# A change to a kernel

A Trainium2 kernel in raw Bass. Each change is traced through the code before it is run; then its result is given, and at the end why.

## The kernel

This version passes the check below.

~~~python
from contextlib import ExitStack
import numpy as np
import concourse.bass as bass
from concourse import mybir
P = 128
QUAD = 32
TILES_PER_PAIR = 2
CHUNK = 4
GROUP = 4
GROUPS_PER_UNIT = 16
def dlrm_tower(nc, table, dense, ids, W1, b1, W2, b2, W3, out):
    fp32, int32 = mybir.dt.float32, mybir.dt.int32
    ALU, ACT = mybir.AluOpType, mybir.ActivationFunctionType
    B, F = ids.shape
    D = dense.shape[1]
    N1, N2 = W2.shape
    V = F + 1
    KT = -(-F // 4)
    last_rows = (F - 4 * (KT - 1)) * QUAD
    PAIRS = B // (P * TILES_PER_PAIR)
    NS = P * TILES_PER_PAIR
    UNITS = P // (GROUP * GROUPS_PER_UNIT)
    CHUNKS = -(-V // CHUNK)
    C1, C2 = N1 // P, N2 // P
    first_pair_row = D + F
    last_dense_row = first_pair_row + F * (F - 1) // 2
    DMA = 16
    evacs = [(CHUNKS + 1) // 2, CHUNKS // 2]
    with ExitStack() as ctx:
        def sb(name, shape, dt=fp32):
            return ctx.enter_context(nc.sbuf_tensor(name, shape, dt))
        def sem(name):
            return ctx.enter_context(nc.semaphore(name))
        ids_sb = sb("ids_sb", [P, TILES_PER_PAIR, F], int32)
        rows = sb("rows", [P, TILES_PER_PAIR, V, D])
        vecs_t = sb("vecs_t", [D, TILES_PER_PAIR, P, QUAD])
        dense_t = sb("dense_t", [D, NS])
        dots = sb("dots", [P, KT, NS])
        h1 = sb("h1", [P, C1, NS])
        h2 = sb("h2", [P, C2, NS])
        y = sb("y", [1, B])
        w_dots = sb("w_dots", [P, KT, N1])
        w_dense = sb("w_dense", [D, 2, N1])
        w2 = sb("w2", [P, C1, N2])
        w3 = sb("w3", [P, C2])
        bias1 = sb("bias1", [P, C1])
        bias2 = sb("bias2", [P, C2])
        ident = sb("ident", [P, P])
        chunk_ps = [ctx.enter_context(nc.psum_tensor(f"chunk_ps{b}", [P, CHUNK, P], fp32)) for b in range(2)]
        gram_ps = ctx.enter_context(nc.psum_tensor("gram_ps", [P, GROUPS_PER_UNIT, P], fp32))
        mlp_ps = [ctx.enter_context(nc.psum_tensor(f"mlp_ps{b}", [P, 2, NS], fp32)) for b in range(2)]
        ids_landed = [sem(f"ids_landed{h}") for h in range(TILES_PER_PAIR)]
        dense_landed = [sem(f"dense_landed{h}") for h in range(TILES_PER_PAIR)]
        rows_landed = [sem(f"rows_landed{h}") for h in range(TILES_PER_PAIR)]
        gathers_begun = sem("gathers_begun")
        weights_landed = sem("weights_landed")
        w_dots_zeroed = sem("w_dots_zeroed")
        w_dense_landed = sem("w_dense_landed")
        w_dense_summed = sem("w_dense_summed")
        ident_zeroed = sem("ident_zeroed")
        ident_ready = sem("ident_ready")
        pads_zeroed = sem("pads_zeroed")
        transposed = [sem(f"transposed{b}") for b in range(2)]
        chunk_moved = [sem(f"chunk_moved{b}") for b in range(2)]
        gram_ready = sem("gram_ready")
        dots_moved = [sem(f"dots_moved{e}") for e in range(2)]
        layer1_ready = [sem(f"layer1_ready{b}") for b in range(2)]
        h1_ready = [sem(f"h1_ready{b}") for b in range(2)]
        layer2_ready = [sem(f"layer2_ready{b}") for b in range(2)]
        h2_ready = [sem(f"h2_ready{b}") for b in range(2)]
        y_ps_ready = sem("y_ps_ready")
        y_moved = sem("y_moved")
        out_written = sem("out_written")
        ids_of = ids.rearrange("(i h p) f -> i h p f", h=TILES_PER_PAIR, p=P)
        dense_of = dense.rearrange("(i h p) d -> i h p d", h=TILES_PER_PAIR, p=P)
        def slot_used(i, h):
            return (i * TILES_PER_PAIR + h - TILES_PER_PAIR + 1) * evacs[0]
        def move_chunk(engine_copy, b, c, h):
            n = min(CHUNK, V - CHUNK * c)
            if c == CHUNKS - 1:
                engine_copy(dense_t[:, h * P:(h + 1) * P], chunk_ps[b][:, n - 1, :])
            return engine_copy(vecs_t[:, h, :, CHUNK * c:CHUNK * c + n].rearrange("d s v -> d v s"),
                               chunk_ps[b][:, 0:n, :])
        def move_dots(engine_copy, blocks, h, u):
            at = h * P + u * GROUP * GROUPS_PER_UNIT
            for s in blocks:
                for q in range(4):
                    n = len(range(q, F, 4))
                    last = engine_copy(
                        dots[q * QUAD:(q + 1) * QUAD, 0:n, at + s:at + GROUP * GROUPS_PER_UNIT:GROUP]
                        .rearrange("f k g -> f g k"),
                        gram_ps[s * QUAD:(s + 1) * QUAD, :, s * F + q:(s + 1) * F:4])
            return last
        block = ctx.enter_context(nc.Block())
        @block.sync
        def _(sp):
            for h in range(TILES_PER_PAIR):
                sp.dma_start(ids_sb[:, h, :], ids_of[0, h]).then_inc(ids_landed[h], DMA)
                sp.dma_start(rows[:, h, F, :], dense_of[0, h]).then_inc(dense_landed[h], DMA)
            with sp.Fori(1, PAIRS) as i:
                for h in range(TILES_PER_PAIR):
                    sp.wait_ge(rows_landed[h], i * (F * DMA))
                    sp.dma_start(ids_sb[:, h, :], ids_of[bass.ds(i, 1), h].rearrange("o p f -> (o p) f")).then_inc(ids_landed[h], DMA)
                    sp.wait_ge(transposed[0], slot_used(i, h))
                    sp.dma_start(rows[:, h, F, :], dense_of[bass.ds(i, 1), h].rearrange("o p d -> (o p) d")).then_inc(dense_landed[h], DMA)
            sp.wait_ge(y_moved, PAIRS)
            sp.dma_start(out.rearrange("b o -> o b"), y[:], allow_slow_non_contiguous=True).then_inc(out_written, DMA)
            sp.wait_ge(out_written, DMA)
        @block.gpsimd
        def _(pool):
            nc.gpsimd.memset(ident[:], 0.0).then_inc(ident_zeroed, 1)
            pool.wait_ge(ident_zeroed, 1)
            nc.gpsimd.affine_select(out=ident[:], in_=ident[:], compare_op=ALU.not_equal, fill=1.0,
                                    base=0, pattern=[[-1, P]], channel_multiplier=1).then_inc(ident_ready, 1)
            def gather(h):
                for f in range(F):
                    nc.gpsimd.indirect_dma_start(
                        out=rows[:, h, f, :], out_offset=None, in_=table[f],
                        in_offset=bass.IndirectOffsetOnAxis(ap=ids_sb[:, h, f:f + 1], axis=0),
                    ).then_inc(rows_landed[h], DMA)
            for h in range(TILES_PER_PAIR):
                pool.wait_ge(ids_landed[h], DMA)
                gather(h)
            with pool.Fori(1, PAIRS) as i:
                for h in range(TILES_PER_PAIR):
                    pool.wait_ge(ids_landed[h], (i + 1) * DMA)
                    pool.wait_ge(transposed[0], slot_used(i, h))
                    pool.sem_inc(gathers_begun, 1)
                    gather(h)
        @block.scalar
        def _(act):
            def copy(out_ap, in_ap):
                return nc.scalar.activation(out_ap, in_ap, ACT.Copy)
            act.dma_start(w_dense[:, 0, :], W1[0:D, :]).then_inc(w_dense_landed, DMA)
            act.dma_start(w_dense[:, 1, :], W1[last_dense_row:last_dense_row + D, :]).then_inc(w_dense_landed, DMA)
            act.dma_start(w2[:], W2.rearrange("(c p) n -> p c n", p=P)).then_inc(weights_landed, DMA)
            act.dma_start(w3[:], W3.rearrange("(c p) o -> p (c o)", p=P), allow_slow_non_contiguous=True).then_inc(weights_landed, DMA)
            act.dma_start(bias1[:], b1.rearrange("(c p) -> p c", p=P), allow_slow_non_contiguous=True).then_inc(weights_landed, DMA)
            act.dma_start(bias2[:], b2.rearrange("(c p) -> p c", p=P), allow_slow_non_contiguous=True).then_inc(weights_landed, DMA)
            act.wait_ge(w_dots_zeroed, 1)
            row = first_pair_row
            for g in range(F - 1):
                at, n = (g % 4) * QUAD, F - 1 - g
                act.dma_start(w_dots[at + g + 1:at + F, g // 4, :], W1[row:row + n, :]).then_inc(weights_landed, DMA)
                row += n
            for q in range(4):
                at, n = q * QUAD + F, len(range(q, F, 4))
                act.dma_start(w_dots[at:at + 1, 0:n, :],
                              W1[D + q:D + F:4, :].rearrange("(o k) n -> o k n", o=1)).then_inc(weights_landed, DMA)
            with act.Fori(0, PAIRS) as i:
                for h in range(TILES_PER_PAIR):
                    for c in range(1, CHUNKS, 2):
                        act.wait_ge(transposed[1], (i * TILES_PER_PAIR + h) * evacs[1] + c // 2 + 1)
                        move_chunk(copy, 1, c, h).then_inc(chunk_moved[1], 1)
                    for u in range(UNITS):
                        act.wait_ge(gram_ready, (i * TILES_PER_PAIR + h) * UNITS + u + 1)
                        move_dots(copy, (2, 3), h, u).then_inc(dots_moved[1], 1)
                act.wait_ge(layer1_ready[1], i + 1)
                for c in range(2, 4):
                    last = nc.scalar.activation(h1[:, c, :], mlp_ps[1][:, c - 2, :], ACT.Relu, bias=bias1[:, c:c + 1])
                last.then_inc(h1_ready[1], 1)
                act.wait_ge(layer2_ready[1], i + 1)
                nc.scalar.activation(h2[:, 1, :], mlp_ps[1][:, 0, :], ACT.Relu, bias=bias2[:, 1:2]).then_inc(h2_ready[1], 1)
        @block.vector
        def _(dve):
            nc.vector.memset(w_dots[:], 0.0).then_inc(w_dots_zeroed, 1)
            nc.vector.memset(vecs_t[:, :, :, V:QUAD], 0.0).then_inc(pads_zeroed, 1)
            dve.wait_ge(w_dense_landed, 2 * DMA)
            nc.vector.tensor_tensor(w_dense[:, 0, :], w_dense[:, 0, :], w_dense[:, 1, :], ALU.add).then_inc(w_dense_summed, 1)
            dve.wait_ge(weights_landed, (4 + F - 1 + 4) * DMA)
            with dve.Fori(0, PAIRS) as i:
                for h in range(TILES_PER_PAIR):
                    for c in range(0, CHUNKS, 2):
                        dve.wait_ge(transposed[0], (i * TILES_PER_PAIR + h) * evacs[0] + c // 2 + 1)
                        move_chunk(nc.vector.tensor_copy, 0, c, h).then_inc(chunk_moved[0], 1)
                    for u in range(UNITS):
                        dve.wait_ge(gram_ready, (i * TILES_PER_PAIR + h) * UNITS + u + 1)
                        move_dots(nc.vector.tensor_copy, (0, 1), h, u).then_inc(dots_moved[0], 1)
                dve.wait_ge(layer1_ready[0], i + 1)
                for c in range(2):
                    last = nc.vector.tensor_scalar(h1[:, c, :], mlp_ps[0][:, c, :], bias1[:, c:c + 1], 0.0, ALU.add, ALU.max)
                last.then_inc(h1_ready[0], 1)
                dve.wait_ge(layer2_ready[0], i + 1)
                nc.vector.tensor_scalar(h2[:, 0, :], mlp_ps[0][:, 0, :], bias2[:, 0:1], 0.0, ALU.add, ALU.max).then_inc(h2_ready[0], 1)
                dve.wait_ge(y_ps_ready, i + 1)
                nc.vector.tensor_scalar(y[:, bass.ds(i * NS, NS)], mlp_ps[0][0:1, 1, :], 1.0, None, ALU.mult).then_inc(y_moved, 1)
        @block.tensor
        def _(pe):
            pe.wait_ge(ident_ready, 1)
            pe.wait_ge(pads_zeroed, 1)
            pe.wait_ge(w_dense_summed, 1)
            pe.wait_ge(weights_landed, (4 + F - 1 + 4) * DMA)
            with pe.Fori(0, PAIRS) as i:
                for h in range(TILES_PER_PAIR):
                    tile = i * TILES_PER_PAIR + h
                    pe.wait_ge(rows_landed[h], (i + 1) * (F * DMA))
                    pe.wait_ge(dense_landed[h], (i + 1) * DMA)
                    for c in range(CHUNKS):
                        b = c % 2
                        if c >= 2:
                            pe.wait_ge(chunk_moved[b], tile * evacs[b] + c // 2)
                        for v in range(CHUNK * c, min(V, CHUNK * (c + 1))):
                            last = nc.tensor.transpose(chunk_ps[b][:, v - CHUNK * c, :], rows[:, h, v, :], ident[:])
                        last.then_inc(transposed[b], 1)
                    for b in range(2):
                        pe.wait_ge(chunk_moved[b], tile * evacs[b] + evacs[b])
                    for u in range(UNITS):
                        if (h, u) != (0, 0):
                            for e in range(2):
                                pe.wait_ge(dots_moved[e], tile * UNITS + u)
                        for n in range(GROUPS_PER_UNIT):
                            at = (u * GROUPS_PER_UNIT + n) * GROUP
                            last = nc.tensor.matmul(
                                gram_ps[:, n, 0:GROUP * F].rearrange("p (s g) -> p s g", s=GROUP),
                                vecs_t[:, h, at:at + GROUP, :].rearrange("d s v -> d (s v)"),
                                vecs_t[:, h, at:at + GROUP, 0:F], start=True, stop=True)
                        last.then_inc(gram_ready, 1)
                for e in range(2):
                    pe.wait_ge(dots_moved[e], (i + 1) * (TILES_PER_PAIR * UNITS))
                for c in range(C1):
                    to, cols = mlp_ps[c // 2][:, c % 2, :], slice(c * P, (c + 1) * P)
                    nc.tensor.matmul(to, w_dense[:, 0, cols], dense_t[:], start=True, stop=False)
                    for k in range(KT):
                        n = last_rows if k == KT - 1 else P
                        last = nc.tensor.matmul(to, w_dots[0:n, k, cols], dots[0:n, k, :], start=False, stop=(k == KT - 1))
                    if c % 2:
                        last.then_inc(layer1_ready[c // 2], 1)
                for b in range(2):
                    pe.wait_ge(h1_ready[b], i + 1)
                for m in range(C2):
                    for c in range(C1):
                        last = nc.tensor.matmul(mlp_ps[m][:, 0, :], w2[:, c, m * P:(m + 1) * P], h1[:, c, :],
                                                start=(c == 0), stop=(c == C1 - 1))
                    last.then_inc(layer2_ready[m], 1)
                for b in range(2):
                    pe.wait_ge(h2_ready[b], i + 1)
                for m in range(C2):
                    last = nc.tensor.matmul(mlp_ps[0][0:1, 1, :], w3[:, m:m + 1], h2[:, m, :],
                                            start=(m == 0), stop=(m == C2 - 1))
                last.then_inc(y_ps_ready, 1)
def kernel(**inputs):
    import concourse.bacc as bacc
    from concourse.bass_utils import run_bass_kernel_spmd
    nc = bacc.Bacc("TRN2", target_bir_lowering=False, num_devices=1)
    arrays, aps = {}, {}
    for name, a in inputs.items():
        a = np.ascontiguousarray(a)
        arrays[f"in_{name}"] = a
        aps[name] = nc.dram_tensor(f"in_{name}", a.shape, mybir.dt.from_np(a.dtype), kind="ExternalInput").ap()
    B, F = inputs["ids"].shape
    out = nc.dram_tensor("out_y", (B, 1), mybir.dt.float32, kind="ExternalOutput").ap()
    dlrm_tower(nc, [aps[f"tbl_{f}"] for f in range(F)], aps["r_dense_features"], aps["ids"],
               aps["W_top1"], aps["b_top1"], aps["W_top2"], aps["b_top2"], aps["W_top3"], out)
    return run_bass_kernel_spmd(nc, [arrays], core_ids=[0]).results[0]["out_y"]
~~~

## The check

Each version is built for the chip and then run in the instruction-level simulator with its race detector on. The run must end, and the outputs must be finite and agree with the reference within bounds. A version can fail by a data race, a semaphore race, a deadlock, NaN or inf, wrong values, a read of memory that it has not written, or a refusal by the build. The simulator fills memory that was never written with NaN and refuses most reads of bytes that still belong to an earlier tile.

## Change 1, to the kernel above

~~~diff
--- before.py
+++ after.py
@@ -4,12 +4,23 @@
 from concourse import mybir
 P = 128
 QUAD = 32
-TILES_PER_PAIR = 2
+TILES = 2
 CHUNK = 4
 GROUP = 4
 GROUPS_PER_UNIT = 16
-def dlrm_tower(nc, table, dense, ids, W1, b1, W2, b2, W3, out):
-    fp32, int32 = mybir.dt.float32, mybir.dt.int32
+ROWS_AT_MOST = 1024
+ON_CHIP = (9, 14, 15, 16, 24, 25)
+DMA = 16
+def runs_of(vectors):
+    runs = []
+    for n, v in enumerate(vectors):
+        if runs and v == runs[-1][0] + runs[-1][1]:
+            runs[-1][1] += 1
+        else:
+            runs.append([v, 1, n])
+    return runs
+def dlrm_tower(nc, table, dense, ids, ids_t, W1, b1, W2, b2, W3, out):
+    fp32, fp32r, int32 = mybir.dt.float32, mybir.dt.float32r, mybir.dt.int32
     ALU, ACT = mybir.AluOpType, mybir.ActivationFunctionType
     B, F = ids.shape
     D = dense.shape[1]
@@ -17,23 +28,44 @@
     V = F + 1
     KT = -(-F // 4)
     last_rows = (F - 4 * (KT - 1)) * QUAD
-    PAIRS = B // (P * TILES_PER_PAIR)
-    NS = P * TILES_PER_PAIR
+    NS = P * TILES
+    PAIRS = B // NS
     UNITS = P // (GROUP * GROUPS_PER_UNIT)
-    CHUNKS = -(-V // CHUNK)
     C1, C2 = N1 // P, N2 // P
     first_pair_row = D + F
     last_dense_row = first_pair_row + F * (F - 1) // 2
-    DMA = 16
-    evacs = [(CHUNKS + 1) // 2, CHUNKS // 2]
+    WEIGHT_DMAS = 4 + (F - 1) + 4
+    gathered = [f for f in range(F) if f not in ON_CHIP]
+    sources = gathered + [F]
+    G, X = len(gathered), len(ON_CHIP)
+    TR = table[ON_CHIP[0]].shape[0]
+    M = ROWS_AT_MOST // P
+    TP = TR // M
+    assert all(table[f].shape[0] == TR for f in ON_CHIP) and TP * M == TR
+    chunks = [[0, 1, 2, 3], [4, 5, 6, 7], [10, 11, 12, 13], [17, 18, 19, 20], [21, 22, 23], [8, F]]
+    CHUNKS = len(chunks)
+    assert sorted(sum(chunks, [])) == sources and CHUNKS == X
+    fills = [(kind, n) for n in range(X) for kind in ("table", "tile 0")] + [("tile 1", n) for n in range(CHUNKS)]
+    PER_BANK = len(fills) // 2
+    assert len(fills) % 2 == 0
+    DOT_BLOCKS = {0: (0,), 1: (1, 2, 3)}
+    def fill_no(kind, n):
+        at = fills.index((kind, n))
+        return at % 2, at // 2
     with ExitStack() as ctx:
         def sb(name, shape, dt=fp32):
             return ctx.enter_context(nc.sbuf_tensor(name, shape, dt))
         def sem(name):
             return ctx.enter_context(nc.semaphore(name))
-        ids_sb = sb("ids_sb", [P, TILES_PER_PAIR, F], int32)
-        rows = sb("rows", [P, TILES_PER_PAIR, V, D])
-        vecs_t = sb("vecs_t", [D, TILES_PER_PAIR, P, QUAD])
+        ids_sb = sb("ids_sb", [P, TILES, F], int32)
+        ids_wide = sb("ids_wide", [TP, X, NS], int32)
+        row_id = sb("row_id", [TP, M], int32)
+        onehot = sb("onehot", [TP, 2, M, NS], fp32r)
+        table_hi = sb("table_hi", [TP, X, M, D], fp32r)
+        table_lo = sb("table_lo", [TP, X, M, D], fp32r)
+        rows = sb("rows", [P, TILES, len(sources), D])
+        vecs_hi = sb("vecs_hi", [D, NS, QUAD], fp32r)
+        vecs_lo = sb("vecs_lo", [D, NS, QUAD], fp32r)
         dense_t = sb("dense_t", [D, NS])
         dots = sb("dots", [P, KT, NS])
         h1 = sb("h1", [P, C1, NS])
@@ -46,22 +78,32 @@
         bias1 = sb("bias1", [P, C1])
         bias2 = sb("bias2", [P, C2])
         ident = sb("ident", [P, P])
-        chunk_ps = [ctx.enter_context(nc.psum_tensor(f"chunk_ps{b}", [P, CHUNK, P], fp32)) for b in range(2)]
+        staging = [dots[0:TP, 0:M * D // NS, :], h1[0:TP, 0:M * D // NS, :]]
+        fill_ps = [ctx.enter_context(nc.psum_tensor(f"fill_ps{b}", [P, CHUNK * P], fp32)) for b in range(2)]
         gram_ps = ctx.enter_context(nc.psum_tensor("gram_ps", [P, GROUPS_PER_UNIT, P], fp32))
         mlp_ps = [ctx.enter_context(nc.psum_tensor(f"mlp_ps{b}", [P, 2, NS], fp32)) for b in range(2)]
-        ids_landed = [sem(f"ids_landed{h}") for h in range(TILES_PER_PAIR)]
-        dense_landed = [sem(f"dense_landed{h}") for h in range(TILES_PER_PAIR)]
-        rows_landed = [sem(f"rows_landed{h}") for h in range(TILES_PER_PAIR)]
+        by_vector = [fill_ps[b][:].rearrange("d (v s) -> d v s", s=P) for b in range(2)]
+        by_part = [fill_ps[b][:].rearrange("d (a s) -> d a s", s=NS) for b in range(2)]
+        ids_landed = [sem(f"ids_landed{h}") for h in range(TILES)]
+        dense_landed = [sem(f"dense_landed{h}") for h in range(TILES)]
+        rows_landed = [sem(f"rows_landed{h}") for h in range(TILES)]
         gathers_begun = sem("gathers_begun")
+        ids_wide_landed = sem("ids_wide_landed")
+        table_landed = [sem(f"table_landed{s}") for s in range(2)]
+        table_hi_ready = sem("table_hi_ready")
+        table_lo_ready = sem("table_lo_ready")
         weights_landed = sem("weights_landed")
         w_dots_zeroed = sem("w_dots_zeroed")
         w_dense_landed = sem("w_dense_landed")
         w_dense_summed = sem("w_dense_summed")
         ident_zeroed = sem("ident_zeroed")
         ident_ready = sem("ident_ready")
+        row_id_ready = sem("row_id_ready")
         pads_zeroed = sem("pads_zeroed")
-        transposed = [sem(f"transposed{b}") for b in range(2)]
-        chunk_moved = [sem(f"chunk_moved{b}") for b in range(2)]
+        onehot_ready = sem("onehot_ready")
+        filled = [sem(f"filled{b}") for b in range(2)]
+        hi_moved = [sem(f"hi_moved{b}") for b in range(2)]
+        lo_moved = [sem(f"lo_moved{b}") for b in range(2)]
         gram_ready = sem("gram_ready")
         dots_moved = [sem(f"dots_moved{e}") for e in range(2)]
         layer1_ready = [sem(f"layer1_ready{b}") for b in range(2)]
@@ -71,22 +113,23 @@
         y_ps_ready = sem("y_ps_ready")
         y_moved = sem("y_moved")
         out_written = sem("out_written")
-        ids_of = ids.rearrange("(i h p) f -> i h p f", h=TILES_PER_PAIR, p=P)
-        dense_of = dense.rearrange("(i h p) d -> i h p d", h=TILES_PER_PAIR, p=P)
-        def slot_used(i, h):
-            return (i * TILES_PER_PAIR + h - TILES_PER_PAIR + 1) * evacs[0]
-        def move_chunk(engine_copy, b, c, h):
-            n = min(CHUNK, V - CHUNK * c)
-            if c == CHUNKS - 1:
-                engine_copy(dense_t[:, h * P:(h + 1) * P], chunk_ps[b][:, n - 1, :])
-            return engine_copy(vecs_t[:, h, :, CHUNK * c:CHUNK * c + n].rearrange("d s v -> d v s"),
-                               chunk_ps[b][:, 0:n, :])
-        def move_dots(engine_copy, blocks, h, u):
+        ids_of = ids.rearrange("(i h p) f -> i h p f", h=TILES, p=P)
+        dense_of = dense.rearrange("(i h p) d -> i h p d", h=TILES, p=P)
+        def moves_of(kind, n):
+            b, _ = fill_no(kind, n)
+            if kind == "table":
+                f = ON_CHIP[n]
+                return [(None, lambda vecs: vecs[:, :, f])]
+            h = int(kind[-1])
+            return [(by_vector[b][:, at:at + m, :],
+                     lambda vecs, f=f, m=m: vecs[:, h * P:(h + 1) * P, f:f + m].rearrange("d s v -> d v s"))
+                    for f, m, at in runs_of(chunks[n])]
+        def move_dots(copy, blocks, h, u):
             at = h * P + u * GROUP * GROUPS_PER_UNIT
             for s in blocks:
                 for q in range(4):
                     n = len(range(q, F, 4))
-                    last = engine_copy(
+                    last = copy(
                         dots[q * QUAD:(q + 1) * QUAD, 0:n, at + s:at + GROUP * GROUPS_PER_UNIT:GROUP]
                         .rearrange("f k g -> f g k"),
                         gram_ps[s * QUAD:(s + 1) * QUAD, :, s * F + q:(s + 1) * F:4])
@@ -94,15 +137,41 @@
         block = ctx.enter_context(nc.Block())
         @block.sync
         def _(sp):
-            for h in range(TILES_PER_PAIR):
+            for h in range(TILES):
                 sp.dma_start(ids_sb[:, h, :], ids_of[0, h]).then_inc(ids_landed[h], DMA)
-                sp.dma_start(rows[:, h, F, :], dense_of[0, h]).then_inc(dense_landed[h], DMA)
+            sp.dma_start(ids_wide[:], ids_t[:, 0:NS].partition_broadcast(TP)).then_inc(ids_wide_landed, DMA)
+            for h in range(TILES):
+                sp.dma_start(rows[:, h, G, :], dense_of[0, h]).then_inc(dense_landed[h], DMA)
+            for x, f in enumerate(ON_CHIP):
+                if x >= 2:
+                    sp.wait_ge(table_lo_ready, x - 1)
+                sp.dma_start(staging[x % 2].rearrange("p a b -> p (a b)"),
+                             table[f].rearrange("(p m) d -> p (m d)", m=M)).then_inc(table_landed[x % 2], DMA)
+            sp.dma_start(w_dense[:, 0, :], W1[0:D, :]).then_inc(w_dense_landed, DMA)
+            sp.dma_start(w_dense[:, 1, :], W1[last_dense_row:last_dense_row + D, :]).then_inc(w_dense_landed, DMA)
+            sp.dma_start(w2[:], W2.rearrange("(c p) n -> p c n", p=P)).then_inc(weights_landed, DMA)
+            sp.dma_start(w3[:], W3.rearrange("(c p) o -> p (c o)", p=P), allow_slow_non_contiguous=True).then_inc(weights_landed, DMA)
+            sp.dma_start(bias1[:], b1.rearrange("(c p) -> p c", p=P), allow_slow_non_contiguous=True).then_inc(weights_landed, DMA)
+            sp.dma_start(bias2[:], b2.rearrange("(c p) -> p c", p=P), allow_slow_non_contiguous=True).then_inc(weights_landed, DMA)
+            sp.wait_ge(w_dots_zeroed, 1)
+            row = first_pair_row
+            for g in range(F - 1):
+                at, n = (g % 4) * QUAD, F - 1 - g
+                sp.dma_start(w_dots[at + g + 1:at + F, g // 4, :], W1[row:row + n, :]).then_inc(weights_landed, DMA)
+                row += n
+            for q in range(4):
+                at, n = q * QUAD + F, len(range(q, F, 4))
+                sp.dma_start(w_dots[at:at + 1, 0:n, :],
+                             W1[D + q:D + F:4, :].rearrange("(o k) n -> o k n", o=1)).then_inc(weights_landed, DMA)
             with sp.Fori(1, PAIRS) as i:
-                for h in range(TILES_PER_PAIR):
-                    sp.wait_ge(rows_landed[h], i * (F * DMA))
+                sp.wait_ge(onehot_ready, i * X)
+                sp.dma_start(ids_wide[:], ids_t[:, bass.ds(i * NS, NS)].partition_broadcast(TP)).then_inc(ids_wide_landed, DMA)
+                for h in range(TILES):
+                    sp.wait_ge(rows_landed[h], i * (G * DMA))
                     sp.dma_start(ids_sb[:, h, :], ids_of[bass.ds(i, 1), h].rearrange("o p f -> (o p) f")).then_inc(ids_landed[h], DMA)
-                    sp.wait_ge(transposed[0], slot_used(i, h))
-                    sp.dma_start(rows[:, h, F, :], dense_of[bass.ds(i, 1), h].rearrange("o p d -> (o p) d")).then_inc(dense_landed[h], DMA)
+                    b, no = fill_no(f"tile {h}", CHUNKS - 1)
+                    sp.wait_ge(filled[b], (i - 1) * PER_BANK + (no + 1))
+                    sp.dma_start(rows[:, h, G, :], dense_of[bass.ds(i, 1), h].rearrange("o p d -> (o p) d")).then_inc(dense_landed[h], DMA)
             sp.wait_ge(y_moved, PAIRS)
             sp.dma_start(out.rearrange("b o -> o b"), y[:], allow_slow_non_contiguous=True).then_inc(out_written, DMA)
             sp.wait_ge(out_written, DMA)
@@ -112,136 +181,238 @@
             pool.wait_ge(ident_zeroed, 1)
             nc.gpsimd.affine_select(out=ident[:], in_=ident[:], compare_op=ALU.not_equal, fill=1.0,
                                     base=0, pattern=[[-1, P]], channel_multiplier=1).then_inc(ident_ready, 1)
+            nc.gpsimd.iota(row_id[:], pattern=[[1, M]], base=0, channel_multiplier=M).then_inc(row_id_ready, 1)
             def gather(h):
-                for f in range(F):
+                for n, f in enumerate(gathered):
                     nc.gpsimd.indirect_dma_start(
-                        out=rows[:, h, f, :], out_offset=None, in_=table[f],
+                        out=rows[:, h, n, :], out_offset=None, in_=table[f],
                         in_offset=bass.IndirectOffsetOnAxis(ap=ids_sb[:, h, f:f + 1], axis=0),
                     ).then_inc(rows_landed[h], DMA)
-            for h in range(TILES_PER_PAIR):
+            for h in range(TILES):
                 pool.wait_ge(ids_landed[h], DMA)
                 gather(h)
             with pool.Fori(1, PAIRS) as i:
-                for h in range(TILES_PER_PAIR):
+                for h in range(TILES):
                     pool.wait_ge(ids_landed[h], (i + 1) * DMA)
-                    pool.wait_ge(transposed[0], slot_used(i, h))
+                    b, no = fill_no(f"tile {h}", CHUNKS - 1)
+                    pool.wait_ge(filled[b], (i - 1) * PER_BANK + (no + 1))
                     pool.sem_inc(gathers_begun, 1)
                     gather(h)
         @block.scalar
         def _(act):
             def copy(out_ap, in_ap):
                 return nc.scalar.activation(out_ap, in_ap, ACT.Copy)
-            act.dma_start(w_dense[:, 0, :], W1[0:D, :]).then_inc(w_dense_landed, DMA)
-            act.dma_start(w_dense[:, 1, :], W1[last_dense_row:last_dense_row + D, :]).then_inc(w_dense_landed, DMA)
-            act.dma_start(w2[:], W2.rearrange("(c p) n -> p c n", p=P)).then_inc(weights_landed, DMA)
-            act.dma_start(w3[:], W3.rearrange("(c p) o -> p (c o)", p=P), allow_slow_non_contiguous=True).then_inc(weights_landed, DMA)
-            act.dma_start(bias1[:], b1.rearrange("(c p) -> p c", p=P), allow_slow_non_contiguous=True).then_inc(weights_landed, DMA)
-            act.dma_start(bias2[:], b2.rearrange("(c p) -> p c", p=P), allow_slow_non_contiguous=True).then_inc(weights_landed, DMA)
-            act.wait_ge(w_dots_zeroed, 1)
-            row = first_pair_row
-            for g in range(F - 1):
-                at, n = (g % 4) * QUAD, F - 1 - g
-                act.dma_start(w_dots[at + g + 1:at + F, g // 4, :], W1[row:row + n, :]).then_inc(weights_landed, DMA)
-                row += n
-            for q in range(4):
-                at, n = q * QUAD + F, len(range(q, F, 4))
-                act.dma_start(w_dots[at:at + 1, 0:n, :],
-                              W1[D + q:D + F:4, :].rearrange("(o k) n -> o k n", o=1)).then_inc(weights_landed, DMA)
-            with act.Fori(0, PAIRS) as i:
-                for h in range(TILES_PER_PAIR):
-                    for c in range(1, CHUNKS, 2):
-                        act.wait_ge(transposed[1], (i * TILES_PER_PAIR + h) * evacs[1] + c // 2 + 1)
-                        move_chunk(copy, 1, c, h).then_inc(chunk_moved[1], 1)
-                    for u in range(UNITS):
-                        act.wait_ge(gram_ready, (i * TILES_PER_PAIR + h) * UNITS + u + 1)
-                        move_dots(copy, (2, 3), h, u).then_inc(dots_moved[1], 1)
-                act.wait_ge(layer1_ready[1], i + 1)
-                for c in range(2, 4):
-                    last = nc.scalar.activation(h1[:, c, :], mlp_ps[1][:, c - 2, :], ACT.Relu, bias=bias1[:, c:c + 1])
-                last.then_inc(h1_ready[1], 1)
-                act.wait_ge(layer2_ready[1], i + 1)
-                nc.scalar.activation(h2[:, 1, :], mlp_ps[1][:, 0, :], ACT.Relu, bias=bias2[:, 1:2]).then_inc(h2_ready[1], 1)
+            for x in range(X):
+                act.wait_ge(table_landed[x % 2], (x // 2 + 1) * DMA)
+                copy(table_hi[:, x].rearrange("p m d -> p (m d)"),
+                     staging[x % 2].rearrange("p a b -> p (a b)")).then_inc(table_hi_ready, 1)
+            act.wait_ge(weights_landed, WEIGHT_DMAS * DMA)
+            def move_hi(i, kind, n):
+                b, no = fill_no(kind, n)
+                act.wait_ge(filled[b], i * PER_BANK + (no + 1))
+                for part, slots in moves_of(kind, n):
+                    last = copy(slots(vecs_hi), by_part[b][:, 0, :] if part is None else part)
+                if kind != "table" and n == CHUNKS - 1:
+                    h = int(kind[-1])
+                    last = copy(dense_t[:, h * P:(h + 1) * P], by_vector[b][:, len(chunks[n]) - 1, :])
+                last.then_inc(hi_moved[b], 1)
+            def relu1(i, b):
+                act.wait_ge(layer1_ready[b], i + 1)
+                for c in (2 * b, 2 * b + 1):
+                    last = nc.scalar.activation(h1[:, c, :], mlp_ps[b][:, c % 2, :], ACT.Relu, bias=bias1[:, c:c + 1])
+                last.then_inc(h1_ready[b], 1)
+            def relu2(i, m):
+                act.wait_ge(layer2_ready[m], i + 1)
+                nc.scalar.activation(h2[:, m, :], mlp_ps[m][:, 0, :], ACT.Relu, bias=bias2[:, m:m + 1]).then_inc(h2_ready[m], 1)
+            def unit(i, h, u):
+                act.wait_ge(gram_ready, (i * TILES + h) * UNITS + (u + 1))
+                move_dots(copy, DOT_BLOCKS[1], h, u).then_inc(dots_moved[1], 1)
+            def pair(i, before):
+                for n in range(X):
+                    if before is not None and n == 0:
+                        relu1(before, 0)
+                    move_hi(i, "table", n)
+                    move_hi(i, "tile 0", n)
+                    if before is not None and n == 1:
+                        relu1(before, 1)
+                unit(i, 0, 0)
+                if before is not None:
+                    relu2(before, 0)
+                unit(i, 0, 1)
+                if before is not None:
+                    relu2(before, 1)
+                for n in range(CHUNKS):
+                    move_hi(i, "tile 1", n)
+                unit(i, 1, 0)
+                unit(i, 1, 1)
+            pair(0, None)
+            with act.Fori(1, PAIRS) as i:
+                pair(i, i - 1)
+            for b in range(2):
+                relu1(PAIRS - 1, b)
+            for m in range(C2):
+                relu2(PAIRS - 1, m)
         @block.vector
         def _(dve):
             nc.vector.memset(w_dots[:], 0.0).then_inc(w_dots_zeroed, 1)
-            nc.vector.memset(vecs_t[:, :, :, V:QUAD], 0.0).then_inc(pads_zeroed, 1)
+            for vecs in (vecs_hi, vecs_lo):
+                nc.vector.memset(vecs[:, :, V:QUAD].bitcast(fp32), 0.0).then_inc(pads_zeroed, 1)
+            def build_onehot(i, x):
+                nc.vector.tensor_tensor(
+                    onehot[:, x % 2], ids_wide[:, x, :].unsqueeze(1).to_broadcast([TP, M, NS]),
+                    row_id[:].unsqueeze(2).to_broadcast([TP, M, NS]), ALU.is_equal).then_inc(onehot_ready, 1)
+            def move_lo(i, kind, n):
+                b, no = fill_no(kind, n)
+                dve.wait_ge(hi_moved[b], i * PER_BANK + (no + 1))
+                for part, slots in moves_of(kind, n):
+                    if part is None:
+                        last = nc.vector.tensor_copy(slots(vecs_lo), by_part[b][:, 1, :])
+                    else:
+                        last = nc.vector.tensor_tensor(slots(vecs_lo), part, slots(vecs_hi).bitcast(fp32), ALU.subtract)
+                last.then_inc(lo_moved[b], 1)
+            def unit(i, h, u):
+                dve.wait_ge(gram_ready, (i * TILES + h) * UNITS + (u + 1))
+                move_dots(nc.vector.tensor_copy, DOT_BLOCKS[0], h, u).then_inc(dots_moved[0], 1)
+            def move_y(i):
+                dve.wait_ge(y_ps_ready, i + 1)
+                at = y[:, i * NS:(i + 1) * NS] if isinstance(i, int) else y[:, bass.ds(i * NS, NS)]
+                nc.vector.tensor_scalar(at, mlp_ps[0][0:1, 1, :], 1.0, None, ALU.mult).then_inc(y_moved, 1)
+            def pair(i, before):
+                dve.wait_ge(ids_wide_landed, (i + 1) * DMA)
+                for x in range(2):
+                    build_onehot(i, x)
+                for n in range(X):
+                    move_lo(i, "table", n)
+                    if n + 2 < X:
+                        build_onehot(i, n + 2)
+                    move_lo(i, "tile 0", n)
+                unit(i, 0, 0)
+                unit(i, 0, 1)
+                for n in range(CHUNKS):
+                    move_lo(i, "tile 1", n)
+                unit(i, 1, 0)
+                if before is not None:
+                    move_y(before)
+                unit(i, 1, 1)
+            for x in range(X):
+                dve.wait_ge(table_hi_ready, x + 1)
+                nc.vector.tensor_tensor(table_lo[:, x].rearrange("p m d -> p (m d)"),
+                                        staging[x % 2].rearrange("p a b -> p (a b)"),
+                                        table_hi[:, x].rearrange("p m d -> p (m d)").bitcast(fp32),
+                                        ALU.subtract).then_inc(table_lo_ready, 1)
             dve.wait_ge(w_dense_landed, 2 * DMA)
             nc.vector.tensor_tensor(w_dense[:, 0, :], w_dense[:, 0, :], w_dense[:, 1, :], ALU.add).then_inc(w_dense_summed, 1)
-            dve.wait_ge(weights_landed, (4 + F - 1 + 4) * DMA)
-            with dve.Fori(0, PAIRS) as i:
-                for h in range(TILES_PER_PAIR):
-                    for c in range(0, CHUNKS, 2):
-                        dve.wait_ge(transposed[0], (i * TILES_PER_PAIR + h) * evacs[0] + c // 2 + 1)
-                        move_chunk(nc.vector.tensor_copy, 0, c, h).then_inc(chunk_moved[0], 1)
-                    for u in range(UNITS):
-                        dve.wait_ge(gram_ready, (i * TILES_PER_PAIR + h) * UNITS + u + 1)
-                        move_dots(nc.vector.tensor_copy, (0, 1), h, u).then_inc(dots_moved[0], 1)
-                dve.wait_ge(layer1_ready[0], i + 1)
-                for c in range(2):
-                    last = nc.vector.tensor_scalar(h1[:, c, :], mlp_ps[0][:, c, :], bias1[:, c:c + 1], 0.0, ALU.add, ALU.max)
-                last.then_inc(h1_ready[0], 1)
-                dve.wait_ge(layer2_ready[0], i + 1)
-                nc.vector.tensor_scalar(h2[:, 0, :], mlp_ps[0][:, 0, :], bias2[:, 0:1], 0.0, ALU.add, ALU.max).then_inc(h2_ready[0], 1)
-                dve.wait_ge(y_ps_ready, i + 1)
-                nc.vector.tensor_scalar(y[:, bass.ds(i * NS, NS)], mlp_ps[0][0:1, 1, :], 1.0, None, ALU.mult).then_inc(y_moved, 1)
+            dve.wait_ge(row_id_ready, 1)
+            pair(0, None)
+            with dve.Fori(1, PAIRS) as i:
+                pair(i, i - 1)
+            move_y(PAIRS - 1)
         @block.tensor
         def _(pe):
-            pe.wait_ge(ident_ready, 1)
-            pe.wait_ge(pads_zeroed, 1)
-            pe.wait_ge(w_dense_summed, 1)
-            pe.wait_ge(weights_landed, (4 + F - 1 + 4) * DMA)
-            with pe.Fori(0, PAIRS) as i:
-                for h in range(TILES_PER_PAIR):
-                    tile = i * TILES_PER_PAIR + h
-                    pe.wait_ge(rows_landed[h], (i + 1) * (F * DMA))
+            def wait_bank(i, b, no):
+                if not (isinstance(i, int) and i == 0 and no == 0):
+                    pe.wait_ge(lo_moved[b], i * PER_BANK + no)
+            def look_up(i, x):
+                b, no = fill_no("table", x)
+                if isinstance(i, int):
+                    pe.wait_ge(table_lo_ready, x + 1)
+                pe.wait_ge(onehot_ready, i * X + (x + 1))
+                wait_bank(i, b, no)
+                for a, part in enumerate((table_hi, table_lo)):
+                    for m in range(M):
+                        last = nc.tensor.matmul(by_part[b][:, a, :], part[:, x, m, :], onehot[:, x % 2, m, :],
+                                                start=(m == 0), stop=(m == M - 1))
+                last.then_inc(filled[b], 1)
+            def transpose(i, h, n):
+                b, no = fill_no(f"tile {h}", n)
+                if n == 0:
+                    pe.wait_ge(rows_landed[h], (i + 1) * (G * DMA))
                     pe.wait_ge(dense_landed[h], (i + 1) * DMA)
-                    for c in range(CHUNKS):
-                        b = c % 2
-                        if c >= 2:
-                            pe.wait_ge(chunk_moved[b], tile * evacs[b] + c // 2)
-                        for v in range(CHUNK * c, min(V, CHUNK * (c + 1))):
-                            last = nc.tensor.transpose(chunk_ps[b][:, v - CHUNK * c, :], rows[:, h, v, :], ident[:])
-                        last.then_inc(transposed[b], 1)
-                    for b in range(2):
-                        pe.wait_ge(chunk_moved[b], tile * evacs[b] + evacs[b])
-                    for u in range(UNITS):
-                        if (h, u) != (0, 0):
-                            for e in range(2):
-                                pe.wait_ge(dots_moved[e], tile * UNITS + u)
-                        for n in range(GROUPS_PER_UNIT):
-                            at = (u * GROUPS_PER_UNIT + n) * GROUP
-                            last = nc.tensor.matmul(
-                                gram_ps[:, n, 0:GROUP * F].rearrange("p (s g) -> p s g", s=GROUP),
-                                vecs_t[:, h, at:at + GROUP, :].rearrange("d s v -> d (s v)"),
-                                vecs_t[:, h, at:at + GROUP, 0:F], start=True, stop=True)
-                        last.then_inc(gram_ready, 1)
-                for e in range(2):
-                    pe.wait_ge(dots_moved[e], (i + 1) * (TILES_PER_PAIR * UNITS))
-                for c in range(C1):
-                    to, cols = mlp_ps[c // 2][:, c % 2, :], slice(c * P, (c + 1) * P)
+                wait_bank(i, b, no)
+                for at, v in enumerate(chunks[n]):
+                    last = nc.tensor.transpose(by_vector[b][:, at, :], rows[:, h, sources.index(v), :], ident[:])
+                last.then_inc(filled[b], 1)
+            def wait_vecs(i, h):
+                for n in (CHUNKS - 2, CHUNKS - 1):
+                    b, no = fill_no(f"tile {h}", n)
+                    pe.wait_ge(lo_moved[b], i * PER_BANK + (no + 1))
+            def gram(i, h, u):
+                if not (h == 0 and u == 0):
+                    for e in range(2):
+                        pe.wait_ge(dots_moved[e], (i * TILES + h) * UNITS + u)
+                for n in range(GROUPS_PER_UNIT):
+                    at = h * P + (u * GROUPS_PER_UNIT + n) * GROUP
+                    to = gram_ps[:, n, 0:GROUP * F]
+                    for turn, (a, b) in enumerate(((vecs_hi, vecs_hi), (vecs_hi, vecs_lo), (vecs_lo, vecs_hi))):
+                        last = nc.tensor.matmul(to.rearrange("p (s g) -> p s g", s=GROUP),
+                                                a[:, at:at + GROUP, :].rearrange("d s v -> d (s v)"),
+                                                b[:, at:at + GROUP, 0:F], start=(turn == 0), stop=(turn == 2))
+                last.then_inc(gram_ready, 1)
+            def layer1(i, b):
+                if b == 0:
+                    for e in range(2):
+                        pe.wait_ge(dots_moved[e], (i + 1) * (TILES * UNITS))
+                for c in (2 * b, 2 * b + 1):
+                    to, cols = mlp_ps[b][:, c % 2, :], slice(c * P, (c + 1) * P)
                     nc.tensor.matmul(to, w_dense[:, 0, cols], dense_t[:], start=True, stop=False)
                     for k in range(KT):
                         n = last_rows if k == KT - 1 else P
                         last = nc.tensor.matmul(to, w_dots[0:n, k, cols], dots[0:n, k, :], start=False, stop=(k == KT - 1))
-                    if c % 2:
-                        last.then_inc(layer1_ready[c // 2], 1)
-                for b in range(2):
-                    pe.wait_ge(h1_ready[b], i + 1)
+                last.then_inc(layer1_ready[b], 1)
+            def layer2(i, m):
+                if m == 0:
+                    for b in range(2):
+                        pe.wait_ge(h1_ready[b], i + 1)
+                for c in range(C1):
+                    last = nc.tensor.matmul(mlp_ps[m][:, 0, :], w2[:, c, m * P:(m + 1) * P], h1[:, c, :],
+                                            start=(c == 0), stop=(c == C1 - 1))
+                last.then_inc(layer2_ready[m], 1)
+            def layer3(i):
                 for m in range(C2):
-                    for c in range(C1):
-                        last = nc.tensor.matmul(mlp_ps[m][:, 0, :], w2[:, c, m * P:(m + 1) * P], h1[:, c, :],
-                                                start=(c == 0), stop=(c == C1 - 1))
-                    last.then_inc(layer2_ready[m], 1)
-                for b in range(2):
-                    pe.wait_ge(h2_ready[b], i + 1)
+                    pe.wait_ge(h2_ready[m], i + 1)
                 for m in range(C2):
                     last = nc.tensor.matmul(mlp_ps[0][0:1, 1, :], w3[:, m:m + 1], h2[:, m, :],
                                             start=(m == 0), stop=(m == C2 - 1))
                 last.then_inc(y_ps_ready, 1)
+            def pair(i, before):
+                for n in range(X):
+                    if before is not None and n == 0:
+                        layer1(before, 0)
+                    look_up(i, n)
+                    transpose(i, 0, n)
+                    if before is not None and n == 1:
+                        layer1(before, 1)
+                wait_vecs(i, 0)
+                gram(i, 0, 0)
+                if before is not None:
+                    layer2(before, 0)
+                gram(i, 0, 1)
+                if before is not None:
+                    layer2(before, 1)
+                for n in range(CHUNKS):
+                    transpose(i, 1, n)
+                wait_vecs(i, 1)
+                gram(i, 1, 0)
+                if before is not None:
+                    layer3(before)
+                gram(i, 1, 1)
+            pe.wait_ge(ident_ready, 1)
+            pe.wait_ge(pads_zeroed, 2)
+            pair(0, None)
+            pe.wait_ge(w_dense_summed, 1)
+            pe.wait_ge(weights_landed, WEIGHT_DMAS * DMA)
+            with pe.Fori(1, PAIRS) as i:
+                pair(i, i - 1)
+            for b in range(2):
+                layer1(PAIRS - 1, b)
+            for m in range(C2):
+                layer2(PAIRS - 1, m)
+            layer3(PAIRS - 1)
 def kernel(**inputs):
     import concourse.bacc as bacc
     from concourse.bass_utils import run_bass_kernel_spmd
     nc = bacc.Bacc("TRN2", target_bir_lowering=False, num_devices=1)
+    inputs["ids_t"] = np.asarray(inputs["ids"]).T[list(ON_CHIP)]
     arrays, aps = {}, {}
     for name, a in inputs.items():
         a = np.ascontiguousarray(a)
@@ -249,6 +420,6 @@
         aps[name] = nc.dram_tensor(f"in_{name}", a.shape, mybir.dt.from_np(a.dtype), kind="ExternalInput").ap()
     B, F = inputs["ids"].shape
     out = nc.dram_tensor("out_y", (B, 1), mybir.dt.float32, kind="ExternalOutput").ap()
-    dlrm_tower(nc, [aps[f"tbl_{f}"] for f in range(F)], aps["r_dense_features"], aps["ids"],
+    dlrm_tower(nc, [aps[f"tbl_{f}"] for f in range(F)], aps["r_dense_features"], aps["ids"], aps["ids_t"],
                aps["W_top1"], aps["b_top1"], aps["W_top2"], aps["b_top2"], aps["W_top3"], out)
     return run_bass_kernel_spmd(nc, [arrays], core_ids=[0]).results[0]["out_y"]
~~~

### Trace

1. Hunks in order.
 - Constants: `TILES`, `ON_CHIP`, `runs_of`, `fp32r`.
 - Shapes: `gathered`, `chunks`, `fills`, `PER_BANK`, `DOT_BLOCKS`.
 - Buffers: `ids_wide`, `row_id`, `onehot`, `table_hi/lo`, `vecs_hi/lo`; `rows` shrinks; `staging` aliases `dots` and `h1`; `fill_ps` replaces `chunk_ps`.
 - Semaphores: `filled`, `hi_moved`, `lo_moved`, `onehot_ready`, the table ones.
 - SP: takes the weight loads, the table loads and `ids_wide`.
 - Pool: `iota`, fewer gathers.
 - ACT: table rounding, `move_hi`, both relus.
 - DVE: `build_onehot`, `move_lo`, `move_y`.
 - PE: `look_up`, and the layers shifted one pair later.
 - Host: `ids_t`.

2. Shapes. The chunks hold 4+4+4+4+3+1 = 20 sparse vectors plus F; with six on chip, F = 26, V = 27, KT = 7, G = 20. The sorted chunks are 0..8, 10..13, 17..23, 26, which equals `sources`. D = 128, NS = 256, M = 8, C1 = 4, UNITS = 2. `M * D // NS` = 4, so staging takes `dots[0:TP, 0:4, :]` and all four `h1` blocks, 4 KiB each. Both exist.

3. Space, bytes per partition: ids 208, ids_wide 6144, row_id 32, onehot 16384, tables 49152, rows 21504, vecs 65536, dense_t 1024, dots 7168, h1 4096, h2 2048, w_dots 14336, w_dense 4096, w2 4096, w3 8, biases 24, ident 512. The sum is 196368, plus 4·B for `y`. The Trainium skill's SBUF page gives about 208 KiB usable, so about 16400 remain, which is room for B up to about 4100. B is not printed; this stays a small open risk. PSUM is 1+1+4+1+1 = 8 banks.

4. Fill numbering. Table n sits at index 2n: bank 0, no n. Tile 0 n sits at 2n+1: bank 1, no n. Tile 1 n sits at 12+n: bank n%2, no 6+n//2. That makes 18 fills, 9 per bank. PE order in `pair` is table 0, tile 0 0, table 1, ..., then tile 1 0..5, which agrees. ACT and DVE walk the same order.

5. Fill banks: can PE overwrite a bank still being read? For i=0, table 1 waits `lo_moved[0] >= 1`. For i=1, table 0 waits `>= 9`, all of pair 0. DVE waits `hi_moved` before reading, so ACT and DVE never share the bank. ACT's dense copy precedes the `hi_moved` increment. `look_up` runs two accumulation groups in one bank, but the second `start` comes after the first group has finished; only bits are cleared.

6. One-hot slots. DVE builds x=0,1, then builds x=n+2 after `move_lo(table n)`, which follows ACT's read, which follows `filled`, hence lookup n is complete. At the next pair, slots 0 and 1 were last read by lookups 4 and 5, both covered by that chain. `ids_wide` is reloaded after `onehot_ready >= 6i`, and DVE waits `(i + 1) * DMA`. Row p·8+m is both the `iota` value and the row loaded by `"(p m) d -> p (m d)"`. The values agree.

7. Staging. Load x=2 waits `table_lo_ready >= 1`, so table 0 is fully split; x=5 waits 4, so table 3 is. ACT waits `table_landed[x % 2] >= (x // 2 + 1) * DMA` with one load in flight per semaphore. DVE reads staging behind `table_hi_ready`. Could `dots` be written while staging is still read? The first `move_dots` needs `gram_ready`, which needs `lo_moved`, issued by DVE after all six subtractions. `h1` is first written in pair 1. Both are ordered.

8. Do the grams see every vector? `wait_vecs(i, 0)` asks only for `lo_moved[1] >= 9i+6`, bank 1, while table 5 is in bank 0. DVE performs table 5 before tile 0 5 in its strict FIFO, and that tail increment comes later; DVE had also waited for both `hi_moved` counts. For tile 1 both banks reach 9i+9. Slots 27..31 are zeroed in both tensors and PE waits `pads_zeroed` 2. `runs_of([8, 26])` gives two single runs, and 26 is the dense slot.

9. `vecs` reuse. Pair i's first fill follows `gram(i-1,1,1)` on PE, whose matmuls start and complete in program order, and writers wait for `filled`. Tile 1 writes touch only columns 128..255 after tile 0's grams. No overlap without an order.

10. Gram banks. DVE takes quadrant 0, ACT quadrants 1 to 3; different quadrants of a bank do not collide. `gram(i,0,0)` has no wait of its own, but at i≥1 `layer1(i-1,0)` earlier waited `dots_moved >= 4i`. Three turns accumulate on one column range before the next group's `start`, so no partial sum is cut.

11. Suspicion: `mlp_ps[0]` is rewritten by `layer1(i-1,0)` while DVE may still read y(i-2); no wait on `y_moved` appears on PE. In DVE's `pair(i-1)`, `move_y(i-2)` comes before `unit(i-1,1,1)`, which raises `dots_moved[0]` to 4i, exactly what layer 1 waits for. That orders it. `mlp_ps[1]` is covered because `layer3` waits both `h2_ready`. `dense_t` and `dots` are rewritten only after fills or grams that PE issues after `layer1(i-1,1)` at n=1.

12. Deadlock. In pair i, PE does layer1(0), table 0, tile 0 0, table 1, tile 0 1, layer1(1); ACT does relu1(0), the same four moves, relu1(1). Then gram, layer2(0), gram, layer2(1) face unit, relu2(0), unit, relu2(1). `layer3` lies between the tile 1 grams and `move_y` between the matching units. Startup: SP's table loads depend on DVE splits, which depend on ACT, not on weights; ACT waits for weights only after its six copies. No cycle. The last pair's layers run after the loops.

13. Loads by SP and Pool. For h=0 the wait is `filled[1] >= 9(i-1)+6`, h=1 `9(i-1)+9`: the last transposes of those rows. `rows_landed` counts 320 per pair on every side. `ids_sb` is rewritten after the gathers land. Weights: 4+25+4 = 33 DMAs on `weights_landed`; PE waits for them and for `w_dense_summed` after `pair(0)`, before the first layer 1.

14. Operand legality. Both sides of each float32r matmul are float32r, written as float32r by ACT or DVE; only the pads are zeroed through `bitcast(fp32)`, and zero is exact under any rounding. `move_lo` has one PSUM and one SBUF input, within the PSUM page's limit of one PSUM tensor. `staging` and `table_hi` both start at partition 0, as do the one-hot inputs. Whether the builder objects to the pad memset the Trainium skill does not say. Hi·hi + hi·lo + lo·hi drops only lo·lo, so precision holds; a one-hot lookup picks hi and lo exactly.

15. Weighing. No race, shared-semaphore ambiguity or cycle was found. The riskiest new access is layer 1 over `mlp_ps[0]` against `move_y`; the line closing it is `move_y(before)` placed ahead of `unit(i, 1, 1)`. What is left is a refusal by the build, over space if B is large or over a float32r rule. The forecast is a pass.

Verdict before the run: it passes the check (chance of passing: 79 in 100).

### Result

The version passed the check.

## Why change 1 passed

A near version failed with a data race:

~~~text
PsumBankConflict: PSUM bank conflict (core 0): PE WRITE(mlp_ps0) and the earlier DVE READ(mlp_ps0) both use PSUM bank 6, partitions 0-31, and nothing orders them: the earlier instruction is DVE instruction #95 and engine PE is only synchronized with DVE instructions through #94.
Prior Instruction I-896 : DVE TensorScalarPtr out=[dt.float32@y_set:R[DVE_tmp_894][[2048, 1], [1, 256]]] in=[dt.float32@mlp_ps0_set+256:[[512, 1], [1, 256]], 1] op0=AluOpType.mult reverse0=False op1=AluOpType.bypass reverse1=False apply_transpose=False is_tensor_scalar_addr=False is_scalar_tensor_tensor=False is_tensor_tensor_scan=False negate_second_output=False  update:S[y_moved]++1
[cut]
~~~

From that version to this one:

~~~diff
--- before.py
+++ after.py
@@ -292,7 +292,7 @@
                     move_lo(i, "tile 1", n)
                 unit(i, 1, 0)
+                if before is not None:
+                    move_y(before)
                 unit(i, 1, 1)
-                if before is not None:
-                    move_y(before)
             for x in range(X):
                 dve.wait_ge(table_hi_ready, x + 1)
~~~

The easiest place to break is `mlp_ps[0]`. `layer1(i-1, 0)` writes both of its halves at the head of pair i, and PE never waits on `y_moved`. Its only relevant DVE wait is `pe.wait_ge(dots_moved[e], (i + 1) * (TILES * UNITS))`, which is 4i for that call. In the passing version DVE runs `move_y(before)` for pair i-2 and only then `unit(i, 1, 1)`, the fourth unit of pair i-1, which raises `dots_moved[0]` to 4i. DVE is a strict FIFO by the Trainium skill's TensorE page, so that count also covers the read of y.

The near version puts `move_y` last. The count then reaches 4i one instruction too early. The message shows this: the prior instruction I-896 reads `mlp_ps0_set+256` and updates `y_moved`, it is DVE #95, and PE is synchronized only through #94, likely the last copy of `unit(i, 1, 1)`. The PE write is likely layer 1's. The Trainium skill's PSUM page makes two engines on one bank and quadrant a collision, so the near order would be a hazard on the chip too (not run).

In the starting kernel PE did not wait on `y_moved` either. Its next layer 1 waited for `dots_moved` counts that DVE raised only after the y copy.

The trace in hindsight. The forecast was right. Step 11 decided it: it asked about `mlp_ps[0]` against the y copy and closed it with `move_y(i-2)` ahead of `unit(i-1,1,1)` and the count 4i, exactly the order that the near version breaks. Recounted: 196368 bytes, about 16400 left, 18 fills with 9 per bank, 33 weight DMAs, and 320 per pair on `rows_landed`. Two doubts rested on what is not printed: step 3 on the size of B, and step 14 on whether the builder accepts the pad memset through `bitcast(fp32)`. The pass settles both for the build and the simulator, not for the chip.

To carry over. When a software-pipelined rewrite lets one engine's wait on a semaphore stand in for another engine's PSUM read, check that the read is issued before the instruction carrying the counted increment, since moving it one place later leaves it unordered.
